# A change to a kernel

A Trainium2 kernel in raw Bass. Each change is traced through the code before it is run; then its result is given, and at the end why.

## The inputs

From the reference program:

~~~python
kernel_name = 'mk_sandwich_d2_jaxref_r8_50a198'
~~~

The reference program's inputs, by name, type and shape:

~~~text
L0_attn_x: float32 [16, 256, 128]
L0_attn_Wq: float32 [128, 128]
L0_attn_Wk: float32 [128, 128]
L0_attn_Wv: float32 [128, 128]
L0_attn_Wo: float32 [128, 128]
L0_ffn_wqkv: float32 [2, 128, 1536]
L0_ffn_q_scale: float32 [2, 64]
L0_ffn_k_scale: float32 [2, 64]
L0_ffn_wo: float32 [2, 512, 128]
L0_ffn_ln_g: float32 [2, 128]
L0_ffn_ln_b: float32 [2, 128]
L0_ffn_w1: float32 [2, 128, 682]
L0_ffn_b1: float32 [2, 682]
L0_ffn_w2: float32 [2, 341, 128]
L0_ffn_b2: float32 [2, 128]
L1_attn_W_in: float32 [128, 512]
L1_attn_conv_w: float32 [256, 4]
L1_attn_conv_b: float32 [256]
L1_attn_W_x: float32 [256, 96]
L1_attn_W_dt: float32 [64, 256]
L1_attn_b_dt: float32 [256]
L1_attn_A_log: float32 [256, 16]
L1_attn_D: float32 [256]
L1_attn_W_out: float32 [256, 128]
L1_ffn_w_gate: int32 [384, 128]
L1_ffn_w_up: int32 [384, 128]
L1_ffn_w_down: int32 [128, 384]
~~~

## The kernel

This version passes the check below. Parts that the changes do not touch are left out, as marked.

~~~python
import numpy as np
from contextlib import ExitStack, contextmanager
import concourse.bass as bass
from concourse import mybir
F32 = mybir.dt.float32
I32 = mybir.dt.int32
F32R = mybir.dt.float32r
ALU = mybir.AluOpType
ACT = mybir.ActivationFunctionType
AX = mybir.AxisListType
P = 128
BATCH, SEQ, DIM = 16, 256, 128
TPB = SEQ // P
NT = BATCH * TPB
LN_EPS = 1e-5
LEN_SCALE = 2.0 ** 8
AH, ADK = 16, 8
AG = 4
DEPTH, FH, FD, WIN = 2, 8, 64, 64
INNER = FH * FD
HID = DIM * 4 * 2 // 3
HCH = [(0, 114), (114, 114), (228, 113)]
MASKED = 1e30
# ... lines 24 to 59 left out
    xpos = np.stack([c64 * sc * -8.0, s64 * sc * s2 * -8.0, c64 / sc, s64 / sc * s2], 1) * LEN_SCALE
    xpos = xpos.reshape(TPB, P, 4, FD).transpose(1, 0, 2, 3).astype(f)
    wmask = np.full((P, TPB, 192), MASKED, f)
# ... lines 63 to 71 left out
def flat(ap):
    return ap.rearrange("p a c -> p (a c)")
def build(nc, d, out, stop=99):
    ctx = ExitStack()
    names = {}
    def sb(name, shape, dt=F32):
# ... lines 78 to 88 left out
    with ctx:
        X = sb("X", [P, NT, DIM])
        Z = sb("Z", [P, NT, DIM])
        Y = sb("Y", [P, NT, DIM])
        STAT = sb("STAT", [P, NT, 6])
        RSTD = sb("RSTD", [P, NT])
        NMR = sb("NMR", [P, NT])
        EPS = sb("EPS", [P, 2])
        ident = sb("ident", [P, P])
        ps = ctx.enter_context(nc.psum_tensor("ps", [P, 8, 512], F32))
# ... lines 99 to 102 left out
        def wait_alone(e, semaphore, value):
            if e.engine not in passed:
                passed[e.engine] = nc.alloc_semaphore(name=f"passed_{len(passed)}")
            e.wait_ge(semaphore, value)
            e.sem_inc(passed[e.engine], 1)
# ... lines 108 to 176 left out
        def attention():
            with ExitStack() as c:
                def tb(name, shape, dt=F32):
                    return c.enter_context(nc.sbuf_tensor(name, shape, dt))
# ... lines 181 to 205 left out
                NPAIR, NQUAD = len(pairs), len(pairs) // 2
                SBANK, TBANK, OBANK, XBANK = 0, 2, 4, 6
                def past(e, semaphore, value):
                    if not (isinstance(value, int) and value <= 0):
                        e.wait_ge(semaphore, value)
# ... lines 211 to 220 left out
                def run(e, prepare, attend, finish):
                    both = sequences(prepare, attend, finish)
                    with e.Fori(0, BATCH // 2 - 1) as k:
                        both(2 * k + 1, 1, 2 * k, 2 * k + 2)
                        both(2 * k + 2, 0, 2 * k + 1, 2 * k + 3)
                    both(BATCH - 1, 1, BATCH - 2, None)
                    for step in range(NPAIR):
                        finish(BATCH - 1, 1, step)
                with nc.Block() as block:
# ... lines 230 to 246 left out
                                e.tensor_tensor(QK[:, n, :], rot[:, n, 0, :], rot[:, n, 1, :], ALU.add).then_inc(S["qk_ready"], 1)
# ... lines 248 to 281 left out
                        def evac(i, p):
                            if p % 2:
                                e.wait_ge(S["pT_psum"], i * NPAIR + p + 1)
                                past(e, S["pv_done"], i * NQUAD + p // 2 - 1)
                                e.activation(PT[:, p % NPT, :, :, :].rearrange("p a b c -> p (a b c)"), ps[:, TBANK + p % 2, :],
                                             ACT.Copy).then_inc(S["pT_odd"], 1)
# ... lines 288 to 306 left out
                    def _(e):
# ... lines 308 to 320 left out
                        def evac(i, p):
                            if p % 2 == 0:
                                e.wait_ge(S["pT_psum"], i * NPAIR + p + 1)
                                past(e, S["pv_done"], i * NQUAD + p // 2 - 1)
                                e.tensor_copy(PT[:, p % NPT, :, :, :].rearrange("p a b c -> p (a b c)"), ps[:, TBANK + p % 2, :])\
                                 .then_inc(S["pT_even"], 1)
# ... lines 327 to 334 left out
                                e.tensor_tensor(OT[:, :], ps[:, OBANK + u, 0:SEQ], RS[:, :], ALU.mult).then_inc(S["oT_ready"], 1)
# ... lines 336 to 340 left out
                        def attend(i, u, p, before):
                            qt, r, sp = pairs[p]
# ... lines 343 to 345 left out
                            for a in range(2):
                                h = 4 * (2 * sp + a) + r
                                e.tensor_tensor_reduce(SBS[:, p % NSB, a, :], ps[:, SBANK + p % 2, a * SEQ:(a + 1) * SEQ], dist[:, qt, :],
                                                       2.0 ** (-8.0 * h / AH), 3.0e38, ALU.add, ALU.min,
                                                       accum_out=MN[:, u, 2 * p + a:2 * p + a + 1]).then_inc(S["s_moved"], 1)
# ... lines 351 to 356 left out
                    def _(e):
# ... lines 358 to 394 left out
                        def turn(i, p):
                            if p % 2:
                                past(e, S["pT_odd"], i * NQUAD + p // 2)
                            else:
                                past(e, S["pT_even"], i * NQUAD + p // 2)
                            e.wait_ge(S["p_ready"], i * 2 * NPAIR + 2 * p + 2)
                            for a in range(2):
                                for kb in range(TPB):
                                    at = (a * TPB + kb) * P
                                    ins = e.transpose(ps[:, TBANK + p % 2, at:at + P], PR[:, p % NSB, a, kb * P:(kb + 1) * P], ident[:, :])
                            ins.then_inc(S["pT_psum"], 1)
                        def weigh(i, u, k):
# ... lines 407 to 412 left out
                            for kb in range(TPB):
                                for what in range(2):
                                    for g in range(AG):
                                        o = slice(32 * g, 32 * g + 32)
                                        at = what * SEQ + qt * P
# ... lines 418 to 422 left out
                        def finish(i, u, step):
# ... lines 424 to 427 left out
                            if step == 9:
                                e.wait_ge(S["oT_ready"], i + 1)
# ... lines 430 to 432 left out
                        def attend(i, u, p, before):
                            qt, r, sp = pairs[p]
# ... lines 435 to 438 left out
                            for a in range(2):
                                ins = e.matmul(ps[:, SBANK + p % 2, a * SEQ:(a + 1) * SEQ], QKX[rows, u, 2 * sp + a, 0, qt * P:(qt + 1) * P],
                                               QKX[rows, u, 2 * sp + a, 1, :], start=True, stop=True)
                            ins.then_inc(S["s_psum"], 1)
                            if p >= 2:
                                turn(i, p - 2)
                            if p >= 5 and p % 2:
                                weigh(i, u, (p - 5) // 2)
                            if before is not None:
                                finish(before, 1 - u, p)
                        run(e, prepare, attend, finish)
        def make_y():
            y_made = sem("y_made")
            with nc.Block() as block:
                @block.scalar
                def _(e):
                    with e.Fori(0, NT // 4) as i:
                        for t in range(4):
                            k = bass.ds(i * 4 + t, 1)
                            e.activation(flat(Y[:, k, :]), flat(X[:, k, :]), ACT.Identity, scale=RSTD[:, k],
                                         bias=NMR[:, k]).then_inc(y_made, 1)
        def window_attention(l):
            c = ExitStack()
# ... lines 462 to 493 stand in the diff
                        e.dma_start(wqkv[:, :], d["wqkv"][l]).then_inc(S["w_in"], 16)
                        e.dma_start(wo[:, :, :], d["wo"][l].rearrange("(c p) n -> p c n", p=P)).then_inc(S["w_in"], 16)
                        e.dma_start(xpos[:, :, :, :], d["xpos"]).then_inc(S["w_in"], 16)
                        e.dma_start(wmask[:, :, :], d["wmask"]).then_inc(S["w_in"], 16)
                        for n, name in enumerate(("qs", "ks")):
                            row = d[name][l:l + 1, :]
                            e.dma_start(scl[:, 2 * n, :], row.to_broadcast([P, FD])).then_inc(S["w_in"], 16)
                            for x in range(2):
                                o = (1 - x) * FD // 2
                                e.dma_start(scl[:, 2 * n + 1, x * FD // 2:(x + 1) * FD // 2],
                                            row[:, o:o + FD // 2].to_broadcast([P, FD // 2])).then_inc(S["w_in"], 16)
# ... lines 505 to 757 stand in the diff
                def tb(name, shape, dt=F32):
                    return c.enter_context(nc.sbuf_tensor(name + str(l), shape, dt))
                G, TG = 2, 2 * TPB
                NG = BATCH // G
                W1, W2 = tb("g_w1", [P, 2 * HID]), tb("g_w2", [114, 3, DIM])
                W1G = tb("g_w1g", [P, 2 * HID])
                lgb = tb("g_lgb", [P, 2])
                B1 = tb("g_b1", [114, 2, 3])
                center, mean = tb("g_center", [P, P]), tb("g_mean", [P, P])
                HN = tb("g_hn", [P, BATCH, SEQ])
                yg, hT = tb("g_yg", [P, TG, DIM]), tb("g_hT", [P, G, SEQ])
                HC, SQ, RT = tb("g_hc", [P, G * SEQ]), tb("g_sq", [P, G * SEQ]), tb("g_rt", [P, G * SEQ])
                GL, HG = tb("g_gl", [114, 3, G * SEQ]), tb("g_hg", [114, 3, G * SEQ])
                names = ("w_in zeroed w1_scaled b1_psum b1_ready yg_ready yT_psum hT_ready hc_psum hc_ready sq_ready var_psum ln_ready rt_ready "
                         "hn_ready a_psum g_psum gl_ready hg_ready o_psum y_ready").split()
                S = {n: sem(f"g{l}_{n}") for n in names}
                with nc.Block() as block:
                    @block.sync
                    def _(e):
                        e.dma_start(W1[:, :], d["w1"][l]).then_inc(S["w_in"], 16)
                        for n, (o, m) in enumerate(HCH):
                            e.dma_start(W2[0:m, n, :], d["w2b"][l, o:o + m, :]).then_inc(S["w_in"], 16)
                            for x in range(2):
                                e.dma_start(B1[0:m, x, n:n + 1], d["b1"][l, x * HID + o:x * HID + o + m].unsqueeze(1)).then_inc(S["w_in"], 16)
                        e.dma_start(W2[113:114, 2, :], d["w2b"][l, HID:HID + 1, :]).then_inc(S["w_in"], 16)
                        e.dma_start(lgb[:, 0:1], d["lg"][l].unsqueeze(1)).then_inc(S["w_in"], 16)
                        e.dma_start(lgb[:, 1:2], d["lb"][l].unsqueeze(1)).then_inc(S["w_in"], 16)
# ... lines 785 to 787 left out
                    def _(e):
                        e.memset(hT[:, :, 0:1], 0.0).then_inc(S["zeroed"], 1)
                        e.memset(mean[:, :], 1.0 / DIM).then_inc(S["zeroed"], 1)
# ... lines 791 to 810 left out
                    def _(e):
# ... lines 812 to 817 left out
                        with e.Fori(0, NG) as i:
                            e.wait_ge(S["yT_psum"], i + 1)
                            yT = ps[:, 0, :].rearrange("p (b t) -> p b t", b=G)
                            e.tensor_copy(hT[0:64, :, :], yT[0:64, :, :]).then_inc(S["hT_ready"], 1)
                            e.tensor_copy(hT[64:128, :, 1:SEQ], yT[64:128, :, 0:SEQ - 1]).then_inc(S["hT_ready"], 1)
# ... lines 823 to 837 left out
                            e.tensor_tensor(flat(Y[:, k, :]), ps[:, 6, :], flat(Y[:, k, :]), ALU.add).then_inc(S["y_ready"], 1)
# ... lines 839 to 875 left out
        def state_space():
            c = ExitStack()
            with c:
                def tb(name, shape, dt=F32):
                    return c.enter_context(nc.sbuf_tensor(name, shape, dt))
                G, TG = 2, 2 * TPB
                NG = BATCH // G
# ... lines 883 to 886 left out
                A, D = tb("m_A", [P, CH, NST]), tb("m_D", [P, CH])
# ... lines 888 to 910 left out
                                e.dma_start(tile[:, :], d[name]).then_inc(S["w_in"], 16)
# ... lines 912 to 986 left out
                NQ = 4
# ... lines 988 to 999 left out
                R = {n: sem("s_" + n) for n in names2}
# ... lines 1001 to 1125 left out
        def silu_ffn():
            c = ExitStack()
            with c:
                def tb(name, shape, dt=F32):
                    return c.enter_context(nc.sbuf_tensor(name, shape, dt))
                G, TG = 2, 2 * TPB
                NG, NCH, T = BATCH // G, HID1 // P, G * SEQ
# ... lines 1133 to 1263 left out
~~~

## The check

Each version is built for the chip and then run in the instruction-level simulator with its race detector on. The run must end, and the outputs must be finite and agree with the reference within bounds. A version can fail by a data race, a semaphore race, a deadlock, NaN or inf, wrong values, a read of memory that it has not written, or a refusal by the build. The simulator fills memory that was never written with NaN and refuses most reads of bytes that still belong to an earlier tile.

## Change 1, to the kernel above

~~~diff
--- before.py
+++ after.py
@@ -462,32 +462,54 @@
             with c:
                 def tb(name, shape, dt=F32):
                     return c.enter_context(nc.sbuf_tensor(name + str(l), shape, dt))
-                G, TG = 2, 2 * TPB
-                wqkv, wo = tb("w_qkv", [P, 3 * INNER]), tb("w_wo", [P, INNER // P, DIM])
+                NC = INNER // P
+                wqkv, wo = tb("w_qkv", [P, 3 * INNER]), tb("w_wo", [P, NC, DIM])
                 xpos, wmask = tb("w_xpos", [P, TPB, 4, FD]), tb("w_mask", [P, TPB, 192])
                 scl = tb("w_scl", [P, 4, FD])
-                yg, hT = tb("w_yg", [P, TG, DIM]), tb("w_hT", [P, G, SEQ])
-                SQ = tb("w_sq", [P, 2, 2 * INNER])
-                SS, RN = tb("w_ss", [P, TG, 2 * FH]), tb("w_rn", [P, TG, 2 * FH])
-                QK = tb("w_qk", [P, 2, 2 * INNER])
-                RC, RSN = tb("w_rc", [P, 2, 2 * INNER]), tb("w_rs", [P, 2, 2 * INNER])
-                V = tb("w_v", [P, TG, INNER])
-                QKT = tb("w_qkT", [P, 2, INNER // P, G * SEQ])
-                NSB, NPT = 3, 4
-                SBS, PR = tb("w_scores", [P, NSB, 2, 192]), tb("w_probs", [P, NSB, 2, SEQ])
-                PT = tb("w_probsT", [P, NPT, 2, TPB, P])
-                MN, SM = tb("w_min", [P, 32]), tb("w_sum", [P, TG, FH])
-                RI, ON, OT = tb("w_ri", [P, TG, FH]), tb("w_on", [P, INNER]), tb("w_oT", [P, INNER // P, P])
-                names = ("w_in zeroed tables yg_ready yT_psum hT_ready qkv_psum sq_ready ss_ready rn_ready ln_ready v_ready qk_ready "
-                         "rs_ready rc_ready r_ready rT_psum rT_ready s_psum s_moved p_ready pT_psum pT_even pT_odd pv_done "
-                         "ri_ready on_ready oT_psum oT_ready o_psum y_ready").split()
+                yg, hT = tb("w_yg", [P, 2, DIM]), tb("w_hT", [P, SEQ + 1])
+                SQ = tb("w_sq", [P, 2 * INNER])
+                SS, RN = tb("w_ss", [P, 2, 2 * FH]), tb("w_rn", [P, 2, 2 * FH])
+                QK = tb("w_qk", [P, 2 * INNER])
+                RC, RSN = tb("w_rc", [P, 2 * INNER]), tb("w_rs", [P, 2, 2 * INNER])
+                V = tb("w_v", [P, 4, INNER])
+                QT, KT = tb("w_qT", [P, 2, NC, P]), tb("w_kT", [P, 2, NC, SEQ])
+                SBS, PR = tb("w_scores", [P, 4, 2, 192]), tb("w_probs", [P, 4, 2, SEQ])
+                PT = tb("w_probsT", [P, 4, 2, TPB, P])
+                MN, SM = tb("w_min", [P, 4, 4, 2]), tb("w_sum", [P, 4, 4, 2])
+                OT = tb("w_oT", [P, 2, NC, P])
+                names = ("w_in zeroed tables yg_ready yT_psum hT_ready qk_psum v_psum sq_ready sum_ready ss_ready ln_ready rn_ready "
+                         "v_ready qk_ready rs_ready rc_ready r_ready rT_psum rT_ready s_psum s_moved p_ready ri_ready n_ready pT_psum "
+                         "pT_even pT_odd pv_done oT_ready o_psum y_ready").split()
                 S = {n: sem(f"w{l}_{n}") for n in names}
-                NG = BATCH // G
-                pairs = [(b, t, bp, a) for b in range(G) for t in range(TPB) for bp in range(2) for a in range(2)]
-                NPAIR = len(pairs)
                 KEYS = [P, 192]
-                def heads(p):
-                    return [2 * (2 * pairs[p][2] + x) + pairs[p][3] for x in range(2)]
+                SBANK, TBANK, OBANK, QBANK, VBANK = 0, 2, 4, 5, 7
+                SPARE = slice(2 * 192, 512)
+                STEPS = 4
+                def heads(s):
+                    return [4 * (s // 2) + 2 * x + s % 2 for x in range(2)]
+                def past(e, semaphore, value, alone=False):
+                    if not (isinstance(value, int) and value <= 0):
+                        (wait_alone if alone else lambda e, s, v: e.wait_ge(s, v))(e, semaphore, value)
+                def run(e, step):
+                    def steps(T, m):
+                        for s in range(STEPS):
+                            def pair(lag, f):
+                                back, sp = divmod(s - lag, STEPS)
+                                if not isinstance(T, int) or 0 <= T + back < NT:
+                                    f(T + back, (m + back) % 4, sp)
+                            def prep(at, f):
+                                if (s - at) % STEPS == 0:
+                                    ahead = 2 + (s - at) // STEPS
+                                    if not isinstance(T, int) or 0 <= T + ahead < NT:
+                                        f(T + ahead, (m + ahead) % 4)
+                            step(pair, prep)
+                    for T in range(-3, 2):
+                        steps(T, T % 4)
+                    with e.Fori(0, (NT - 4) // 4) as k:
+                        for j in range(4):
+                            steps(4 * k + 2 + j, (2 + j) % 4)
+                    for T in range(NT - 2, NT + 3):
+                        steps(T, T % 4)
                 with nc.Block() as block:
                     @block.sync
                     def _(e):
@@ -505,253 +527,250 @@
                         e.wait_ge(S["w_in"], 160)
                     @block.gpsimd
                     def _(e):
-                        e.memset(hT[:, :, 0:1], 0.0).then_inc(S["zeroed"], 1)
+                        e.memset(hT[:, 0:1], 0.0).then_inc(S["zeroed"], 1)
                         e.memset(PR[:, :, :, :], 0.0).then_inc(S["zeroed"], 1)
                         e.wait_ge(S["w_in"], 160)
                         for t in range(TPB):
                             e.tensor_tensor(xpos[:, t, :, :], xpos[:, t, :, :], scl[:, :, :], ALU.mult).then_inc(S["tables"], 1)
                         e.wait_ge(S["tables"], TPB)
-                        with e.Fori(0, NG) as i:
-                            for t in range(TG):
-                                u = t % 2
-                                for n in range(2):
-                                    e.wait_ge(S["qk_ready"], i * 2 * TG + 2 * t + n + 1)
-                                    if t >= 2:
-                                        e.wait_ge(S["r_ready"], i * TG + t - 1)
-                                    src = QK[:, u, n * INNER:(n + 1) * INNER].rearrange("p (h x c) -> p h x c", h=FH, x=2)
-                                    dst = RSN[:, u, n * INNER:(n + 1) * INNER].rearrange("p (h x c) -> p h x c", h=FH, x=2)
-                                    tab = xpos[:, t % TPB, 2 * n + 1, :].rearrange("p (x c) -> p x c", x=2)
-                                    for x in range(2):
-                                        e.tensor_tensor(dst[:, :, x, :], src[:, :, 1 - x, :],
-                                                        tab[:, x, :].unsqueeze(1).to_broadcast([P, FH, FD // 2]), ALU.mult)\
-                                         .then_inc(S["rs_ready"], 1)
+                        def sines(T, m):
+                            past(e, S["rT_psum"], 2 * (T - 1))
+                            for n in range(2):
+                                e.wait_ge(S["qk_ready"], 2 * T + n + 1)
+                                src = QK[:, n * INNER:(n + 1) * INNER].rearrange("p (h x c) -> p h x c", h=FH, x=2)
+                                dst = RSN[:, m % 2, n * INNER:(n + 1) * INNER].rearrange("p (h x c) -> p h x c", h=FH, x=2)
+                                tab = xpos[:, m % TPB, 2 * n + 1, :].rearrange("p (x c) -> p x c", x=2)
+                                for x in range(2):
+                                    e.tensor_tensor(dst[:, :, x, :], src[:, :, 1 - x, :],
+                                                    tab[:, x, :].unsqueeze(1).to_broadcast([P, FH, FD // 2]), ALU.mult)\
+                                     .then_inc(S["rs_ready"], 1)
+                        def divide(T, m, s):
+                            t = m % TPB
+                            n, to = KEYS[t], 0 if t == 0 else WIN
+                            wait_alone(e, S["ri_ready"], T * STEPS + s + 1)
+                            for x in range(2):
+                                pr = PR[:, s, x, to:to + n]
+                                e.tensor_scalar(pr, pr, SM[:, m, s, x:x + 1], 1.0, ALU.mult, ALU.mult).then_inc(S["n_ready"], 1)
+                        def step(pair, prep):
+                            pair(1, divide)
+                            prep(4, sines)
+                        run(e, step)
                     @block.scalar
                     def _(e):
                         e.preload_act_table_set("natural_log_exp_and_others")
                         e.wait_ge(S["zeroed"], 2)
-                        with e.Fori(0, NG) as i:
-                            wait_alone(e, S["y_ready"], i * TG)
-                            e.activation(yg[:, :, :], Y[:, bass.ds(i * TG, TG), :], ACT.Copy).then_inc(S["yg_ready"], 1)
-                            def squares(t):
-                                u = t % 2
-                                for n in range(2):
-                                    e.wait_ge(S["qkv_psum"], i * 3 * TG + 3 * t + n + 1)
-                                    if t >= 2:
-                                        e.wait_ge(S["ss_ready"], i * TG + t - 1)
-                                    e.activation(SQ[:, u, n * INNER:(n + 1) * INNER], ps[:, 1 + 3 * u + n, :], ACT.Square)\
-                                     .then_inc(S["sq_ready"], 1)
-                                e.wait_ge(S["qkv_psum"], i * 3 * TG + 3 * t + 3)
-                                e.activation(V[:, t, :], ps[:, 3 + 3 * u, :], ACT.Copy).then_inc(S["v_ready"], 1)
-                                e.wait_ge(S["ss_ready"], i * TG + t + 1)
-                                e.activation(RN[:, t, :], SS[:, t, :], ACT.Ln, scale=LEN_SCALE ** 2).then_inc(S["ln_ready"], 1)
-                                e.wait_ge(S["ln_ready"], i * TG + t + 1)
-                                e.activation(RN[:, t, :], RN[:, t, :], ACT.Exp, scale=-0.5).then_inc(S["rn_ready"], 1)
-                            def rotated(t):
-                                for n in range(2):
-                                    e.wait_ge(S["rT_psum"], i * 2 * TG + 2 * t + n + 1)
-                                    e.activation(QKT[:, n, :, t * P:(t + 1) * P], ps[:, 7 * n, :].rearrange("p (c q) -> p c q", q=P),
-                                                 ACT.Copy).then_inc(S["rT_ready"], 1)
-                            for t in range(TG + 1):
-                                if t < TG:
-                                    squares(t)
-                                if t >= 1:
-                                    rotated(t - 1)
-                            def evac(p):
-                                if p % 2 == 1:
-                                    b, t, bp, a = pairs[p]
-                                    e.wait_ge(S["pT_psum"], i * NPAIR + p + 1)
-                                    if p >= NPT:
-                                        e.wait_ge(S["pv_done"], i * NPAIR + p - NPT + 1)
-                                    e.activation(PT[:, p % NPT, :, 0:t + 1, :], ps[:, 3 + p % 3, 0:2 * (t + 1) * P]
-                                                 .rearrange("p (a k q) -> p a k q", a=2, q=P), ACT.Copy).then_inc(S["pT_odd"], 1)
-                            def out_copy(k):
-                                e.wait_ge(S["oT_psum"], i * TG + k + 1)
-                                e.activation(OT[:, :, :], ps[:, 7, :].rearrange("p (c q) -> p c q", q=P), ACT.Copy)\
+                        def stream(T, m):
+                            past(e, S["yT_psum"], T - 1, alone=True)
+                            e.activation(yg[:, m % 2, :], flat(Y[:, bass.ds(T, 1), :]), ACT.Copy).then_inc(S["yg_ready"], 1)
+                        def squares(T, m):
+                            past(e, S["ss_ready"], T)
+                            for n in range(2):
+                                e.wait_ge(S["qk_psum"], 2 * T + n + 1)
+                                e.activation(SQ[:, n * INNER:(n + 1) * INNER], ps[:, QBANK + n, :], ACT.Square).then_inc(S["sq_ready"], 1)
+                        def roots(T, m):
+                            rn = RN[:, m % 2, :]
+                            e.wait_ge(S["ss_ready"], T + 1)
+                            e.activation(rn, SS[:, m % 2, :], ACT.Ln, scale=LEN_SCALE ** 2).then_inc(S["ln_ready"], 1)
+                            e.wait_ge(S["ln_ready"], T + 1)
+                            e.activation(rn, rn, ACT.Exp, scale=-0.5).then_inc(S["rn_ready"], 1)
+                        def values(T, m):
+                            e.wait_ge(S["v_psum"], T + 1)
+                            e.activation(V[:, m, :], ps[:, VBANK, :], ACT.Copy).then_inc(S["v_ready"], 1)
+                        def queries(T, m):
+                            e.wait_ge(S["rT_psum"], 2 * T + 1)
+                            e.activation(QT[:, m % 2, :, :], ps[:, VBANK, :].rearrange("p (c q) -> p c q", q=P), ACT.Copy)\
+                             .then_inc(S["rT_ready"], 1)
+                        def keys(T, m):
+                            e.wait_ge(S["rT_psum"], 2 * T + 2)
+                            e.activation(KT[:, m // 2, :, m % 2 * P:(m % 2 + 1) * P], ps[:, VBANK, :].rearrange("p (c q) -> p c q", q=P),
+                                         ACT.Copy).then_inc(S["rT_ready"], 1)
+                        def exps(T, m, s):
+                            t = m % TPB
+                            n, to = KEYS[t], 0 if t == 0 else WIN
+                            past(e, S["pT_psum"], T * STEPS + s - 3)
+                            for x in range(2):
+                                e.wait_ge(S["s_moved"], (T * STEPS + s) * 2 + x + 1)
+                                e.activation(PR[:, s, x, to:to + n], SBS[:, s, x, 0:n], ACT.Exp, scale=-1.0,
+                                             bias=MN[:, m, s, x:x + 1], accum_out=SM[:, m, s, x:x + 1]).then_inc(S["p_ready"], 1)
+                        def evac(T, m, s):
+                            if s % 2 == 1:
+                                t = m % TPB
+                                e.wait_ge(S["pT_psum"], T * STEPS + s + 1)
+                                past(e, S["pv_done"], (T - 1) * 2 + s // 2 + 1)
+                                e.activation(PT[:, s, :, 0:t + 1, :], ps[:, TBANK + 1, 0:2 * (t + 1) * P]
+                                             .rearrange("p (a k q) -> p a k q", a=2, q=P), ACT.Copy).then_inc(S["pT_odd"], 1)
+                        def out_copy(T, m, s):
+                            if s % 2 == 1:
+                                b = s // 2
+                                past(e, S["o_psum"], T - 1)
+                                e.wait_ge(S["pv_done"], 2 * T + b + 1)
+                                e.activation(OT[:, m % 2, 2 * b:2 * b + 2, :],
+                                             ps[:, OBANK, 2 * b * P:(2 * b + 2) * P].rearrange("p (c q) -> p c q", q=P), ACT.Copy)\
                                  .then_inc(S["oT_ready"], 1)
-                            for p in range(NPAIR + 2):
-                                if p < NPAIR:
-                                    b, t, bp, a = pairs[p]
-                                    if p >= NSB:
-                                        e.wait_ge(S["pT_psum"], i * NPAIR + p - NSB + 1)
-                                    for x, h in enumerate(heads(p)):
-                                        e.wait_ge(S["s_moved"], i * 2 * NPAIR + 2 * p + x + 1)
-                                        n, to = KEYS[t], 0 if t == 0 else WIN
-                                        e.activation(PR[:, p % NSB, x, to:to + n], SBS[:, p % NSB, x, 0:n], ACT.Exp, scale=-1.0,
-                                                     bias=MN[:, 2 * p + x:2 * p + x + 1],
-                                                     accum_out=SM[:, b * TPB + t, h:h + 1]).then_inc(S["p_ready"], 1)
-                                if p >= 2:
-                                    evac(p - 2)
-                                if p >= 6 and p % 4 == 2:
-                                    out_copy((p - 6) // 4)
-                            out_copy(TG - 1)
+                        def step(pair, prep):
+                            prep(0, stream)
+                            prep(3, roots)
+                            pair(0, exps)
+                            prep(5, values)
+                            pair(2, evac)
+                            prep(2, squares)
+                            prep(6, queries)
+                            prep(7, keys)
+                            pair(3, out_copy)
+                        run(e, step)
                     @block.vector
                     def _(e):
                         e.wait_ge(S["tables"], TPB)
                         e.wait_ge(S["zeroed"], 2)
-                        with e.Fori(0, NG) as i:
-                            e.wait_ge(S["yT_psum"], i + 1)
-                            yT = ps[:, 0, :].rearrange("p (b t) -> p b t", b=G)
-                            e.tensor_copy(hT[0:64, :, :], yT[0:64, :, :]).then_inc(S["hT_ready"], 1)
-                            e.tensor_copy(hT[64:128, :, 1:SEQ], yT[64:128, :, 0:SEQ - 1]).then_inc(S["hT_ready"], 1)
-                            def lengths(t):
-                                u = t % 2
-                                e.wait_ge(S["sq_ready"], i * 2 * TG + 2 * t + 2)
-                                e.tensor_reduce(SS[:, t, :], SQ[:, u, :].rearrange("p (h c) -> p h c", c=FD), AX.X, ALU.add)\
-                                 .then_inc(S["ri_ready"], 1)
-                                e.wait_ge(S["ri_ready"], i * (2 * TG) + t + 1)
-                                e.tensor_scalar(SS[:, t, :], SS[:, t, :], 1e-24, None, ALU.max).then_inc(S["ss_ready"], 1)
-                            def rotate(t):
-                                u = t % 2
-                                e.wait_ge(S["rn_ready"], i * TG + t + 1)
-                                if t >= 2:
-                                    e.wait_ge(S["rs_ready"], i * 4 * TG + 4 * (t - 1))
-                                for n in range(2):
-                                    e.tensor_tensor(QK[:, u, n * INNER:(n + 1) * INNER].rearrange("p (h c) -> p h c", c=FD),
-                                                    ps[:, 1 + 3 * u + n, :].rearrange("p (h c) -> p h c", c=FD),
-                                                    RN[:, t, n * FH:(n + 1) * FH].unsqueeze(2).to_broadcast([P, FH, FD]), ALU.mult)\
-                                     .then_inc(S["qk_ready"], 1)
-                                e.wait_ge(S["qk_ready"], i * 2 * TG + 2 * t + 2)
-                                for n in range(2):
-                                    e.tensor_tensor(RC[:, u, n * INNER:(n + 1) * INNER].rearrange("p (h c) -> p h c", c=FD),
-                                                    QK[:, u, n * INNER:(n + 1) * INNER].rearrange("p (h c) -> p h c", c=FD),
-                                                    xpos[:, t % TPB, 2 * n, :].unsqueeze(1).to_broadcast([P, FH, FD]), ALU.mult)\
-                                     .then_inc(S["rc_ready"], 1)
-                                e.wait_ge(S["rc_ready"], i * 2 * TG + 2 * t + 2)
-                                e.wait_ge(S["rs_ready"], i * 4 * TG + 4 * t + 4)
-                                if t >= 2:
-                                    e.wait_ge(S["rT_psum"], i * 2 * TG + 2 * (t - 1))
-                                e.tensor_tensor(RSN[:, u, :], RC[:, u, :], RSN[:, u, :], ALU.add).then_inc(S["r_ready"], 1)
-                            for t in range(TG):
-                                lengths(t)
-                                rotate(t)
-                            def evac(p):
-                                if p % 2 == 0:
-                                    b, t, bp, a = pairs[p]
-                                    e.wait_ge(S["pT_psum"], i * NPAIR + p + 1)
-                                    if p >= NPT:
-                                        e.wait_ge(S["pv_done"], i * NPAIR + p - NPT + 1)
-                                    e.tensor_copy(PT[:, p % NPT, :, 0:t + 1, :], ps[:, 3 + p % 3, 0:2 * (t + 1) * P]
-                                                  .rearrange("p (a k q) -> p a k q", a=2, q=P)).then_inc(S["pT_even"], 1)
-                            def divide(k):
-                                e.wait_ge(S["p_ready"], i * 2 * NPAIR + 8 * k + 8)
-                                e.reciprocal(RI[:, k, :], SM[:, k, :]).then_inc(S["ri_ready"], 1)
-                                e.wait_ge(S["ri_ready"], i * 2 * TG + TG + k + 1)
-                                e.wait_ge(S["pv_done"], i * NPAIR + 4 * k + 4)
-                                e.tensor_tensor(ON[:, :].rearrange("p (h c) -> p h c", c=FD),
-                                                ps[:, 6, :].rearrange("p (h c) -> p h c", c=FD),
-                                                RI[:, k, :].unsqueeze(2).to_broadcast([P, FH, FD]), ALU.mult).then_inc(S["on_ready"], 1)
-                            def residual(k):
-                                e.wait_ge(S["o_psum"], i * TG + k + 1)
-                                r = bass.ds(i * TG + k, 1)
-                                e.tensor_tensor(flat(Y[:, r, :]), ps[:, 6, 0:P], flat(Y[:, r, :]), ALU.add).then_inc(S["y_ready"], 1)
-                            for p in range(NPAIR + 2):
-                                if p < NPAIR:
-                                    b, t, bp, a = pairs[p]
-                                    wait_alone(e, S["s_psum"], i * NPAIR + p + 1)
-                                    n = KEYS[t]
-                                    if p >= NSB:
-                                        wait_alone(e, S["p_ready"], i * 2 * NPAIR + 2 * (p - NSB) + 2)
-                                    for x in range(2):
-                                        e.tensor_tensor_reduce(SBS[:, p % NSB, x, 0:n], ps[:, p % 3, x * 192:x * 192 + n], wmask[:, t, 0:n],
-                                                               1.0, 3.0e38, ALU.add, ALU.min,
-                                                               accum_out=MN[:, 2 * p + x:2 * p + x + 1]).then_inc(S["s_moved"], 1)
-                                if p >= 2:
-                                    evac(p - 2)
-                                if p >= 6 and p % 4 == 2:
-                                    divide((p - 6) // 4)
-                                    residual((p - 6) // 4)
-                            divide(TG - 1)
-                            residual(TG - 1)
+                        def shift(T, m):
+                            t, yT = m % TPB, ps[:, SBANK, SPARE]
+                            past(e, S["v_psum"], T)
+                            e.wait_ge(S["yT_psum"], T + 1)
+                            e.tensor_copy(hT[0:64, t * P:(t + 1) * P], yT[0:64, :]).then_inc(S["hT_ready"], 1)
+                            e.tensor_copy(hT[64:128, t * P + 1:(t + 1) * P + 1], yT[64:128, :]).then_inc(S["hT_ready"], 1)
+                        def lengths(T, m):
+                            ss = SS[:, m % 2, :]
+                            e.wait_ge(S["sq_ready"], 2 * T + 2)
+                            e.tensor_reduce(ss, SQ[:, :].rearrange("p (h c) -> p h c", c=FD), AX.X, ALU.add).then_inc(S["sum_ready"], 1)
+                            e.wait_ge(S["sum_ready"], T + 1)
+                            e.tensor_scalar(ss, ss, 1e-24, None, ALU.max).then_inc(S["ss_ready"], 1)
+                        def norm(T, m):
+                            e.wait_ge(S["rn_ready"], T + 1)
+                            past(e, S["rs_ready"], 4 * T)
+                            for n in range(2):
+                                e.tensor_tensor(QK[:, n * INNER:(n + 1) * INNER].rearrange("p (h c) -> p h c", c=FD),
+                                                ps[:, QBANK + n, :].rearrange("p (h c) -> p h c", c=FD),
+                                                RN[:, m % 2, n * FH:(n + 1) * FH].unsqueeze(2).to_broadcast([P, FH, FD]), ALU.mult)\
+                                 .then_inc(S["qk_ready"], 1)
+                        def cosines(T, m):
+                            for n in range(2):
+                                e.wait_ge(S["qk_ready"], 2 * T + n + 1)
+                                e.tensor_tensor(RC[:, n * INNER:(n + 1) * INNER].rearrange("p (h c) -> p h c", c=FD),
+                                                QK[:, n * INNER:(n + 1) * INNER].rearrange("p (h c) -> p h c", c=FD),
+                                                xpos[:, m % TPB, 2 * n, :].unsqueeze(1).to_broadcast([P, FH, FD]), ALU.mult)\
+                                 .then_inc(S["rc_ready"], 1)
+                        def rotate(T, m):
+                            e.wait_ge(S["rc_ready"], 2 * T + 2)
+                            e.wait_ge(S["rs_ready"], 4 * T + 4)
+                            e.tensor_tensor(RSN[:, m % 2, :], RC[:, :], RSN[:, m % 2, :], ALU.add).then_inc(S["r_ready"], 1)
+                        def move(T, m, s):
+                            t = m % TPB
+                            n = KEYS[t]
+                            past(e, S["p_ready"], (T - 1) * STEPS * 2 + 2 * s + 2)
+                            wait_alone(e, S["s_psum"], T * STEPS + s + 1)
+                            for x in range(2):
+                                e.tensor_tensor_reduce(SBS[:, s, x, 0:n], ps[:, SBANK + s % 2, x * 192:x * 192 + n], wmask[:, t, 0:n],
+                                                       1.0, 3.0e38, ALU.add, ALU.min, accum_out=MN[:, m, s, x:x + 1])\
+                                 .then_inc(S["s_moved"], 1)
+                        def invert(T, m, s):
+                            e.wait_ge(S["p_ready"], (T * STEPS + s) * 2 + 2)
+                            e.reciprocal(SM[:, m, s, :], SM[:, m, s, :]).then_inc(S["ri_ready"], 1)
+                        def evac(T, m, s):
+                            if s % 2 == 0:
+                                t = m % TPB
+                                e.wait_ge(S["pT_psum"], T * STEPS + s + 1)
+                                past(e, S["pv_done"], (T - 1) * 2 + s // 2 + 1)
+                                e.tensor_copy(PT[:, s, :, 0:t + 1, :], ps[:, TBANK, 0:2 * (t + 1) * P]
+                                              .rearrange("p (a k q) -> p a k q", a=2, q=P)).then_inc(S["pT_even"], 1)
+                        def residual(T, m, s):
+                            if s == STEPS - 1:
+                                e.wait_ge(S["o_psum"], T + 1)
+                                r = bass.ds(T, 1)
+                                e.tensor_tensor(flat(Y[:, r, :]), ps[:, SBANK + 1, SPARE], flat(Y[:, r, :]), ALU.add).then_inc(S["y_ready"], 1)
+                        def step(pair, prep):
+                            prep(3, lengths)
+                            pair(0, move)
+                            prep(1, shift)
+                            pair(1, invert)
+                            pair(2, evac)
+                            prep(3, norm)
+                            prep(4, cosines)
+                            prep(5, rotate)
+                            pair(6, residual)
+                        run(e, step)
                     @block.tensor
                     def _(e):
                         e.wait_ge(S["w_in"], 160)
-                        with e.Fori(0, NG) as i:
-                            e.wait_ge(S["yg_ready"], i + 1)
-                            for t in range(TG):
-                                ins = e.transpose(ps[:, 0, t * P:(t + 1) * P], yg[:, t, :], ident[:, :])
-                            ins.then_inc(S["yT_psum"], 1)
-                            e.wait_ge(S["hT_ready"], i * 2 + 2)
-                            hf = hT[:, :, :].rearrange("p b t -> p (b t)")
-                            def project(t):
-                                u = t % 2
-                                if t >= 2:
-                                    e.wait_ge(S["qk_ready"], i * 2 * TG + 2 * (t - 1))
-                                    e.wait_ge(S["v_ready"], i * TG + t - 1)
-                                for n in range(3):
-                                    e.matmul(ps[:, 1 + 3 * u + n, :], hf[:, t * P:(t + 1) * P], wqkv[:, n * INNER:(n + 1) * INNER],
-                                             start=True, stop=True).then_inc(S["qkv_psum"], 1)
-                            def turn_qk(t):
-                                u = t % 2
-                                e.wait_ge(S["r_ready"], i * TG + t + 1)
-                                for n in range(2):
-                                    if t >= 1:
-                                        e.wait_ge(S["rT_ready"], i * 2 * TG + 2 * (t - 1) + n + 1)
-                                    for c4 in range(4):
-                                        ins = e.transpose(ps[:, 7 * n, c4 * P:(c4 + 1) * P],
-                                                          RSN[:, u, n * INNER + c4 * P:n * INNER + (c4 + 1) * P], ident[:, :])
-                                    ins.then_inc(S["rT_psum"], 1)
-                            project(0)
-                            for t in range(TG):
-                                if t + 1 < TG:
-                                    project(t + 1)
-                                turn_qk(t)
-                            e.wait_ge(S["rT_ready"], i * 2 * TG + 2 * TG)
-                            e.wait_ge(S["qk_ready"], i * 2 * TG + 2 * TG)
-                            e.wait_ge(S["v_ready"], i * TG + TG)
-                            def scores(p):
-                                b, t, bp, a = pairs[p]
-                                if p >= 3:
-                                    e.wait_ge(S["s_moved"], i * 2 * NPAIR + 2 * (p - 3) + 2)
-                                r = slice(64 * a, 64 * a + 64)
-                                at, n = b * SEQ + t * P, KEYS[t]
-                                k0 = b * SEQ + (0 if t == 0 else t * P - WIN)
-                                for x in range(2):
-                                    ins = e.matmul(ps[:, p % 3, x * 192:x * 192 + n], QKT[r, 0, 2 * bp + x, at:at + P],
-                                                   QKT[r, 1, 2 * bp + x, k0:k0 + n], start=True, stop=True)
-                                ins.then_inc(S["s_psum"], 1)
-                            def taken(p):
-                                e.wait_ge(S["pT_odd"] if p % 2 else S["pT_even"], i * (NPAIR // 2) + p // 2 + 1)
-                            def turn(p):
-                                b, t, bp, a = pairs[p]
-                                if p >= 3:
-                                    taken(p - 3)
-                                e.wait_ge(S["p_ready"], i * 2 * NPAIR + 2 * p + 2)
-                                for x in range(2):
-                                    for kb in range(t + 1):
-                                        at = (x * (t + 1) + kb) * P
-                                        ins = e.transpose(ps[:, 3 + p % 3, at:at + P], PR[:, p % NSB, x, kb * P:(kb + 1) * P], ident[:, :])
-                                ins.then_inc(S["pT_psum"], 1)
-                            def weigh(p):
-                                b, t, bp, a = pairs[p]
-                                if p % 4 == 0 and p:
-                                    e.wait_ge(S["y_ready"], i * TG + p // 4)
-                                taken(p)
-                                for x, h in enumerate(heads(p)):
-                                    for kb in range(t + 1):
-                                        r = slice(0 if kb == t else WIN, P)
-                                        ins = e.matmul(ps[:, 6, h * FD:(h + 1) * FD], PT[r, p % NPT, x, kb, :],
-                                                       V[r, b * TPB + kb, h * FD:(h + 1) * FD], start=(kb == 0), stop=(kb == t))
-                                ins.then_inc(S["pv_done"], 1)
-                            def out_turn(k):
-                                e.wait_ge(S["on_ready"], i * TG + k + 1)
-                                for c4 in range(4):
-                                    ins = e.transpose(ps[:, 7, c4 * P:(c4 + 1) * P], ON[:, c4 * P:(c4 + 1) * P], ident[:, :])
-                                ins.then_inc(S["oT_psum"], 1)
-                            def out_project(k):
-                                e.wait_ge(S["oT_ready"], i * TG + k + 1)
-                                for c4 in range(4):
-                                    ins = e.matmul(ps[:, 6, 0:P], OT[:, c4, :], wo[:, c4, :], start=(c4 == 0), stop=(c4 == 3))
+                        def turn_stream(T, m):
+                            e.wait_ge(S["yg_ready"], T + 1)
+                            past(e, S["hT_ready"], 2 * T)
+                            e.transpose(ps[:, SBANK, SPARE], yg[:, m % 2, :], ident[:, :]).then_inc(S["yT_psum"], 1)
+                        def project(T, m, n):
+                            at = m % TPB * P
+                            return e.matmul(ps[:, QBANK + n, :], hT[:, at:at + P], wqkv[:, n * INNER:(n + 1) * INNER], start=True, stop=True)
+                        def project_qk(T, m):
+                            e.wait_ge(S["hT_ready"], 2 * T + 2)
+                            past(e, S["qk_ready"], 2 * T)
+                            for n in range(2):
+                                project(T, m, n).then_inc(S["qk_psum"], 1)
+                        def project_v(T, m):
+                            past(e, S["rT_ready"], 2 * T)
+                            project(T, m, 2).then_inc(S["v_psum"], 1)
+                        def turn_rotated(T, m, n):
+                            e.wait_ge(S["r_ready"], T + 1)
+                            if n == 0:
+                                e.wait_ge(S["v_ready"], T + 1)
+                            else:
+                                e.wait_ge(S["rT_ready"], 2 * T + 1)
+                            for c4 in range(NC):
+                                ins = e.transpose(ps[:, VBANK, c4 * P:(c4 + 1) * P],
+                                                  RSN[:, m % 2, n * INNER + c4 * P:n * INNER + (c4 + 1) * P], ident[:, :])
+                            ins.then_inc(S["rT_psum"], 1)
+                        def scores(T, m, s):
+                            t, a = m % TPB, s % 2
+                            if s == 0:
+                                e.wait_ge(S["rT_ready"], 2 * T + 2)
+                            past(e, S["s_moved"], (T * STEPS + s - 1) * 2)
+                            r, n, k0 = slice(64 * a, 64 * a + 64), KEYS[t], 0 if t == 0 else t * P - WIN
+                            for x in range(2):
+                                ins = e.matmul(ps[:, SBANK + s % 2, x * 192:x * 192 + n], QT[r, m % 2, 2 * (s // 2) + x, :],
+                                               KT[r, m // 2, 2 * (s // 2) + x, k0:k0 + n], start=True, stop=True)
+                            ins.then_inc(S["s_psum"], 1)
+                        def taken(T, s):
+                            past(e, S["pT_odd"] if s % 2 else S["pT_even"], 2 * T + s // 2 + 1)
+                        def turn(T, m, s):
+                            t = m % TPB
+                            taken(T + (s - 2) // STEPS, (s - 2) % STEPS)
+                            e.wait_ge(S["n_ready"], (T * STEPS + s) * 2 + 2)
+                            for x in range(2):
+                                for kb in range(t + 1):
+                                    at = (x * (t + 1) + kb) * P
+                                    ins = e.transpose(ps[:, TBANK + s % 2, at:at + P], PR[:, s, x, kb * P:(kb + 1) * P], ident[:, :])
+                            ins.then_inc(S["pT_psum"], 1)
+                        def weigh(T, m, s):
+                            if s % 2 == 0:
+                                return
+                            t, b = m % TPB, s // 2
+                            past(e, S["oT_ready"], 2 * (T - 1) + b + 1)
+                            taken(T, s - 1)
+                            taken(T, s)
+                            for x in range(2):
+                                for kb in range(t + 1):
+                                    r = slice(0 if kb == t else WIN, P)
+                                    for a in range(2):
+                                        h = heads(2 * b + a)[x]
+                                        ins = e.matmul(ps[64 * a:64 * a + 64, OBANK, (2 * b + x) * P:(2 * b + x + 1) * P],
+                                                       V[r, (m - t + kb) % 4, h * FD:(h + 1) * FD], PT[r, 2 * b + a, x, kb, :],
+                                                       start=(kb == 0), stop=(kb == t))
+                            ins.then_inc(S["pv_done"], 1)
+                        def out_project(T, m, s):
+                            if s == STEPS - 1:
+                                e.wait_ge(S["oT_ready"], 2 * T + 2)
+                                past(e, S["y_ready"], T)
+                                for c4 in range(NC):
+                                    ins = e.matmul(ps[:, SBANK + 1, SPARE], OT[:, m % 2, c4, :], wo[:, c4, :], start=(c4 == 0), stop=(c4 == NC - 1))
                                 ins.then_inc(S["o_psum"], 1)
-                            for p in range(NPAIR + 3):
-                                if p < NPAIR:
-                                    scores(p)
-                                if 2 <= p < NPAIR + 2:
-                                    turn(p - 2)
-                                if p >= 3:
-                                    weigh(p - 3)
-                                    if p % 4 == 2:
-                                        out_turn((p - 6) // 4)
-                                        out_project((p - 6) // 4)
+                        def step(pair, prep):
+                            pair(0, scores)
+                            prep(1, project_qk)
+                            prep(4, project_v)
+                            pair(2, turn)
+                            pair(3, weigh)
+                            prep(0, turn_stream)
+                            prep(6, lambda T, m: turn_rotated(T, m, 0))
+                            prep(7, lambda T, m: turn_rotated(T, m, 1))
+                            pair(5, out_project)
+                        run(e, step)
         def gelu_ffn(l):
             c = ExitStack()
             with c:
~~~

### Trace

1. The diff, hunk by hunk.
- Hunk 1: buffers are now rings (`yg`, `SS`, `RN`, `RSN`, `QT`, `KT`, `OT` with 2 slots; `V`, `SBS`, `PR`, `PT` with 4). Banks: scores 0/1, probsT 2/3, PV 4, q/k 5/6, V and rotated transposes 7. `SPARE` is columns 384:512. `run` is a software pipeline.
- Hunk 2, gpsimd: `sines`, plus a new `divide` that scales `PR` in place (`ri_ready`, `n_ready`).
- Scalar: `stream`, `squares`, `roots`, `values`, `queries`, `keys`, `exps`, `evac`, `out_copy`.
- Vector: `shift` reads bank 0 `SPARE`, `move` reads banks 0/1, `invert` works on `SM`, `residual` reads bank 1 `SPARE`.
- Tensor: `turn_stream` writes bank 0 `SPARE`, `weigh` writes transposed output to bank 4, `out_project` writes bank 1 `SPARE`.

2. Schedule. With g = 4T+s, `pair(lag, f)` runs pair g−lag, and `prep(at, f)` runs tile T' at g = 4T'−8+at. NT = 32: the prologue covers T = −3..1, the loop 7×4 tiles T = 2..29, the tail 30..34. In the loop the furthest tile ahead is 31 and the furthest back is 0 (lag 6, T = 2). The smallest run-time waits are `y_ready` ≥ 0 and `o_psum` ≥ 0, so none goes negative. The last work, `residual(31)`, falls at g = 133, inside the tail.

3. `hT`. `shift` writes rows 0:64 at t·128..(t+1)·128 and rows 64:128 one column later. For t = 1, `project` reads 128:256; the upper column 128 came from tile T−1, and the upper column 0 stays at the memset zero. Can `shift(T)` overwrite column 128 early? `past(e, S["v_psum"], T)` holds it until `project_v(T−1)`, the last reader. `project_qk` waits `hT_ready` 2T+2. Closed.

4. Bank 7 chain for tile T. `project_v` (g = 4T−4) waits `rT_ready` 2T, the `keys` copy of T−1. `values` waits `v_psum` T+1. `turn_rotated(0)` waits `v_ready` T+1, `queries` waits `rT_psum` 2T+1, `turn_rotated(1)` waits `rT_ready` 2T+1, `keys` waits `rT_psum` 2T+2. Each access waits on the one before. Banks 5/6: `project_qk` waits `qk_ready` 2T; `norm` follows `squares` through `sq_ready`, `ss_ready` and `rn_ready`.

5. SBUF rings.
- `V` slot m of tile T is last read by `weigh(T+1)` at g = 4T+10; the overwrite waits on `project_v(T+4)` at 4T+12, a later matmul, and matmuls complete in program order.
- `RSN`: `sines(T)` waits `rT_psum` 2(T−1), both transposes of T−2.
- `SQ` waits `ss_ready` T, and `QK` waits `rs_ready` 4T.
- `PR[s]` waits `pT_psum` g−3, the transpose of pair g−4; `SBS[s]` waits the exps of that pair.
- `PT[s]` waits `pv_done` 2(T−1)+s//2+1, the `weigh` that read it.
- `invert` waits `p_ready` 2g+2, `divide` waits `ri_ready` g+1, `turn` waits `n_ready` 2g+2.
The counts match the increments. `divide` touches SBUF only, which GpSimd may do.

6. Values. Scores use chunk 2(s//2)+x, rows 64·(s%2), which is head 4(s//2)+2x+s%2 = `heads(s)[x]`. `weigh` puts head 4b+2x+a in column block c = 2b+x at partitions 64a, which is head 2c+a, the row order of `wo` chunk c. The a = 0 and a = 1 groups interleave but sit in different quadrants, and the x groups run one after another, so no `start` clears an open group. For t = 1, stale `PR` columns 0:64 are dropped by `r = slice(WIN, P)`. The arithmetic agrees with the earlier version.

7. Deadlock? In step g, `turn(g−2)` needs `divide` from step g−1, and `weigh(g−3)` needs `evac` from step g−1. At s = 3, `roots` opens the scalar step and needs `lengths`, which opens the vector step and needs `squares` from s = 2. `out_project(T)` at 4T+8 needs `out_copy` from 4T+6. No cycle appears.

8. Bank 4. `weigh(T, b=1)` writes columns 256:512 after `oT_ready` 2T only, while `out_copy(T, b=0)`, which raises it to 2T+1, reads 0:256. Is that a shared bank in use by two engines? `taken(T, 3)` waits on the scalar `evac` of step 4T+5, which comes behind `out_copy` of step 4T+4 in the scalar engine's strict FIFO queue. The order comes only through that chain; no conflict is followed here.

9. Bank 0 at g = 0. TensorE issues `scores(0, s=0)` into `ps[:, 0, 0:128]` and `ps[:, 0, 192:320]`, then `project_v(1)` (`rT_ready` ≥ 2), then `turn_stream(2)`: `e.transpose(ps[:, SBANK, SPARE], yg[:, m % 2, :], ident[:, :])`. Its waits are `yg_ready` ≥ 3 and `hT_ready` ≥ 4. The first comes from `stream(2)`, which opens the scalar step and waits only `yT_psum` ≥ 1. The second was raised by `shift(1)` at g = −3. `turn` and `weigh` have no pair yet. VectorE's `move(0, s=0)` waits `s_psum` ≥ 1 and then reads `ps[:, SBANK + s % 2, x * 192:x * 192 + n]`, bank 0, all 128 partitions. Does any wait place the transpose before or after those reads? `s_moved` is waited on by TensorE only in `scores`, at value −2 here, so skipped; `move` never waits `yT_psum`. The Trainium skill, page "PSUM — Partial Sum Buffer", states that two engines on one bank and quadrant collide even at disjoint columns, and that the guard must be by bank, not by address. The write and the reads are released by the same `scores` and nothing orders them.

10. A middle trip, g = 40: before `turn_stream(12)`, TensorE waits `n_ready` for pair 38 (vector step 39), `pT_even` for pair 36 and `pT_odd` for pair 37. All of these precede `move` of pair 40. The gap recurs at every s = 0 up to `turn_stream(31)` at g = 116.

11. Remaining spare uses. `shift` (s = 1) against `scores` at s = 2: `project_qk` at s = 1 waits `hT_ready` 2T+2 first, which closes it. `out_project` (s = 0) against `move` of pair g−1 in bank 1: `turn(g−2)` waits `n_ready`, downstream of `invert`, which the vector queue holds behind that `move`. `residual` ends vector step g = 4T+9 reading bank 1 `SPARE`; `scores` at g+2 writes bank 1 after `s_moved` 2(g+1), the `move` of pair g, and `r_ready` from `rotate`, both issued ahead of `residual`. That is a second unordered pair, first at g = 9 against 11.

12. Weighing. Byte for byte, the rings, counts and values hold, and no hang was found. The faults are the two shared banks: the bank 0 transpose against `move`, unordered on every schedule and first met at g = 0, then `residual` against `scores` in bank 1. The Trainium skill does not say at which granularity the race detector compares PSUM accesses; a comparison by bytes alone would let this version through. The check counts bank conflicts as data races, so the forecast is a race in bank 0.

Verdict before the run: it fails with a data race (chance of passing: 35 in 100).

### Result

The version failed with a data race.

~~~text
PsumBankConflict: PSUM bank conflict (core 0): DVE READ(ps) and the earlier PE WRITE(ps) both use PSUM bank 0, partitions 0-31, and nothing orders them: the earlier instruction is PE instruction #4019 and engine DVE is only synchronized with PE instructions through #4017.
Prior Instruction I-5359 :  PE Matmult wait:S[w0_hT_ready]>=4 out=[dt.float32@ps_set+384:[[4096, 128], [1, 128]]] in=[dt.float32@ident_set:[[128, 128], [1, 128]], dt.float32@w_yg0_set:[[256, 128], [1, 128]]] start_tensor_calc=True stop_tensor_calc=True is_transpose=True tile_size=(128, 128) tile_position=(0, 0)  update:S[w0_yT_psum]++1
Current Instruction I-4688 : DVE TENSOR_TENSOR_REDUCE_ADD_MIN out=[dt.float32@w_scores0_set:[[1536, 128], [1, 128]], dt.float32@w_min0_set:[[32, 128], [1, 1]]] in=[dt.float32@ps_set:[[4096, 128], [1, 128]], dt.float32@w_mask0_set:[[384, 128], [1, 128]], 300000000000000000000000000000000000000, 1] isa_opcode=174 verify=True op_name=TENSOR_TENSOR_REDUCE_ADD_MIN rd1_en=True subdim=0 shape=CustomDveShape.TTSS imm2=0.0 row=1 perf_max=0 stateful=False 
~~~

## Trying a fix

Step 9 found it: PE #4019 is `turn_stream(2)`, waiting `w0_hT_ready` ≥ 4, unordered with VectorE's bank 0 `move`, known to PE only through #4017. It needs `s_moved` of that step's pair. Step 11's bank 1 pair needs `y_ready` before odd `scores` at s = 3.

~~~diff
--- before.py
+++ after.py
@@ -695,4 +695,5 @@
                             e.wait_ge(S["yg_ready"], T + 1)
                             past(e, S["hT_ready"], 2 * T)
+                            past(e, S["s_moved"], ((T - 2) * STEPS + 1) * 2)
                             e.transpose(ps[:, SBANK, SPARE], yg[:, m % 2, :], ident[:, :]).then_inc(S["yT_psum"], 1)
                         def project(T, m, n):
@@ -722,4 +723,6 @@
                                 e.wait_ge(S["rT_ready"], 2 * T + 2)
                             past(e, S["s_moved"], (T * STEPS + s - 1) * 2)
+                            if s == STEPS - 1:
+                                past(e, S["y_ready"], T - 1)
                             r, n, k0 = slice(64 * a, 64 * a + 64), KEYS[t], 0 if t == 0 else t * P - WIN
                             for x in range(2):
~~~

`turn_stream(T)` runs at g = 4T−8, so 2(g+1) counts both reads of that step's `move`; its `scores` is already issued. `scores(T, 3)` follows `residual(T−2)`, whose increment makes T−1, and its `out_project` came three steps earlier. Neither wait closes a cycle, and the negative or zero counts occur only as integers. Banks 2 to 7 recount as ordered; a slip in a later, untested part remains the main risk. Chance of passing: 86 in 100.

The patched version passed the check.

The run confirms the two waits together; neither was tried alone, so the `y_ready` line is unproven, and the patched version was not run on a chip. It cures the fault and keeps the spare columns and the pipeline. It gives up the overlap of `turn_stream` with `move` and of `scores` with `residual`, and each wait also holds the TensorE instructions queued behind it. "known to PE only through #4017" is reversed: the message says that VectorE is synchronized with PE through #4017.

## Why change 1 failed

The rule comes from the Trainium skill, "PSUM — Partial Sum Buffer": two engines on one bank and quadrant collide even at disjoint columns. Before the change the transposes stood at the head of a trip, behind `e.wait_ge(S["yg_ready"], i + 1)`, and the scalar copy before them waited for `y_ready` of every earlier `residual`, which the vector queue holds behind the bank's earlier reads. On a chip the overlap would raise `PSUM_COLLISION` and could give wrong reads (not run).

The trace in hindsight. The forecast of a race in bank 0 was right. Step 9 decided it, naming the exact pair and the wait value 4. Step 11 holds by the code: at pair 11 `scores` waits (11−1)·2 = 20, which covers pair 9, and `r_ready` is waited by `turn_rotated` at step 10; both precede `residual`, so neither orders it. The message settles step 12's doubt: for two engines the detector compares by bank and quadrant (here bank 0, partitions 0-31), not by bytes. No run reported the second pair, `residual` against `scores` in bank 1. The first run stopped at bank 0, and the patched version orders both pairs.

To carry over. When a change packs a new result into unused columns of a PSUM bank, list every access by another engine to that bank and quadrant, and find the semaphore waits, with the queue order they pass through, that order each pair; disjoint columns do not separate them.
